# A change to a kernel

A Trainium2 kernel in raw Bass. Each change is traced through the code before it is run; then its result is given, and at the end why.

## The inputs

From the reference program:

~~~python
kernel_name = 'mk_conv_seq_d2_conv_nchw256_57440d'
_drawn_inputs = setup_inputs
def setup_inputs(seed: int = 0):
    np.random.seed(seed)
    _w = jnp.asarray
    def _rec_inputs():
        import jax
        import jax.numpy as jnp
        _gk = jax.random.key(seed)
        x = -0.0002928 + 1 * jax.random.normal(jax.random.fold_in(_gk, 1), (4, 256, 64, 64), jnp.float32)
        return x
    x = _rec_inputs()
    def _L0_conv_setup():
        import jax, jax.numpy as jnp
        import numpy as np
        B, C, W, H = (4, 256, 64, 64)
        D = C // 8
        key = jax.random.key(seed)
        k1, k2, k3, k4, k5 = jax.random.split(key, 5)
        return {'x': jax.random.normal(k1, (B, C, W, H), dtype=jnp.float32), 'q_weight': jax.random.normal(k2, (D, C), dtype=jnp.float32) * 0.05, 'k_weight': jax.random.normal(k3, (D, C), dtype=jnp.float32) * 0.05, 'v_weight': jax.random.normal(k4, (C, C), dtype=jnp.float32) * 0.05, 'gamma': jax.random.normal(k5, (1,), dtype=jnp.float32)}
    _L0_conv_all = _L0_conv_setup()
    _L0_conv_in = {k: v for k, v in _L0_conv_all.items() if k in ('q_weight', 'k_weight', 'v_weight', 'gamma', )}
    del _L0_conv_all
    def _L1_conv_setup():
        import jax, jax.numpy as jnp
        import numpy as np
        key = jax.random.key(seed)
        ks = jax.random.split(key, 6)
        B, C, W, H = (4, 256, 64, 64)
        Ci = C // 8
        s = 0.05
        return {'x': jax.random.normal(ks[0], (B, C, W, H), dtype=jnp.float32), 'wf': jax.random.normal(ks[1], (Ci, C), dtype=jnp.float32) * s, 'bf': jnp.zeros((Ci,), dtype=jnp.float32), 'wg': jax.random.normal(ks[2], (Ci, C), dtype=jnp.float32) * s, 'bg': jnp.zeros((Ci,), dtype=jnp.float32), 'wh': jax.random.normal(ks[3], (Ci, C), dtype=jnp.float32) * s, 'bh': jnp.zeros((Ci,), dtype=jnp.float32), 'wv': jax.random.normal(ks[4], (C, Ci), dtype=jnp.float32) * s, 'bv': jnp.zeros((C,), dtype=jnp.float32), 'gamma': jax.random.normal(ks[5], (1,), dtype=jnp.float32) * 0.1}
    _L1_conv_all = _L1_conv_setup()
    _L1_conv_in = {k: v for k, v in _L1_conv_all.items() if k in ('wf', 'bf', 'wg', 'bg', 'wh', 'bh', 'wv', 'bv', 'gamma', )}
    del _L1_conv_all
    return {
        "x": x,
        "L0_conv_q_weight": _L0_conv_in["q_weight"],
        "L0_conv_k_weight": _L0_conv_in["k_weight"],
        "L0_conv_v_weight": _L0_conv_in["v_weight"],
        "L0_conv_gamma": _L0_conv_in["gamma"],
        "L1_conv_wf": _L1_conv_in["wf"],
        "L1_conv_bf": _L1_conv_in["bf"],
        "L1_conv_wg": _L1_conv_in["wg"],
        "L1_conv_bg": _L1_conv_in["bg"],
        "L1_conv_wh": _L1_conv_in["wh"],
        "L1_conv_bh": _L1_conv_in["bh"],
        "L1_conv_wv": _L1_conv_in["wv"],
        "L1_conv_bv": _L1_conv_in["bv"],
        "L1_conv_gamma": _L1_conv_in["gamma"],
    }
def setup_inputs(seed=0):
    import zlib
    import numpy as np
    out = dict(_drawn_inputs(seed))
    spreads = {'L1_conv_bf': (0.0, 0.8),
     'L1_conv_bg': (0.0, 0.8),
     'L1_conv_bh': (0.0, 0.8),
     'L1_conv_bv': (0.0, 0.8)}
    factors = {'L1_conv_wf': 6.906, 'L1_conv_wg': 6.792, 'L1_conv_wh': 6.804, 'L1_conv_wv': 6.628}
    for name, (base, spread) in spreads.items():
        noise = np.random.default_rng([zlib.crc32(name.encode()), seed]).standard_normal(out[name].shape)
        drawn = base * np.exp(spread * noise) if base else spread * noise
        out[name] = jnp.asarray(drawn.astype(out[name].dtype))
    for name, factor in factors.items():
        out[name] = (out[name] * factor).astype(out[name].dtype)
    return out
~~~

## The kernel

This version passes the check below. Parts that the changes do not touch are left out, as marked.

~~~python
from contextlib import ExitStack
import concourse.bass as bass
from concourse import mybir
F32 = mybir.dt.float32
F32R = mybir.dt.float32r
ALU = mybir.AluOpType
ACT = mybir.ActivationFunctionType
AX = mybir.AxisListType
P = 128
BATCH, C, N, D = 4, 256, 64 * 64, 32
CT = C // P
KT = N // P
QB = 512
NBLK = N // QB
SUB = QB // P
CHUNK = QB
NCH = N // CHUNK
STACK = 3 * D
MAXROW = STACK
KROWS = STACK + 2
HW = 2 * D + 1
L0_POOL = (5, 13, 21, 29)
L1_POOL = (5, 7, 10, 12, 15, 17, 20, 22, 25)
L1_FULL = (8, 18)
L1_HI_DVE = (30, 1)
RING = 8
E_RING = 4
PRIMED = RING
AHEAD = 5
SPLIT_AHEAD = 4
MXSTEPS = 23
LATE = 4
NMX = 3
HI = [["act" if j % 2 == 0 else "dve" for j in range(KT)],
      ["full" if j in L1_FULL else "dve" if j in L1_HI_DVE else "act" for j in range(KT)]]
LO = [["pool" if j in L0_POOL else "dve" for j in range(KT)],
      ["full" if j in L1_FULL else "pool" if j in L1_POOL else "dve" for j in range(KT)]]
def count(kinds, kind, g, j):
    return g * kinds.count(kind) + sum(kinds[t % KT] == kind for t in range(j + 1))
def row_tiles(step):
    return [u for u in range(SUB * NCH) if u * MXSTEPS // (SUB * NCH) == step]
def last_row_step(s):
    return (NCH * s + NCH - 1) * MXSTEPS // (SUB * NCH)
def build(nc, x, wqk, wv, wh, wo, gamma, b_fg, b_h, b_o, out):
    nc.disable_value_cache = True
    with ExitStack() as ctx:
        def sb(name, shape, dt=F32):
            return ctx.enter_context(nc.sbuf_tensor(name, shape, dt))
        def bank(name):
            return ctx.enter_context(nc.psum_tensor(name, [P, QB], F32))
        def sem(name):
            return ctx.enter_context(nc.semaphore(name))
        def sems(name):
            return [sem(f"{name}{layer}") for layer in range(2)]
        x_sb = sb("x_sb", [P, CT, N])
        qs = sb("q_stack", [P, N], F32R)
        ks = sb("k_stack", [P, N], F32R)
        q_now = sb("q_now", [STACK, SUB, P], F32R)
        v_hi = sb("v_hi", [P, KT, C], F32R)
        v_lo = sb("v_lo", [P, KT, C], F32R)
        h_f = sb("h_f", [P, KT, D])
        h_st = sb("h_st", [P, KT, HW], F32R)
        h_full = sb("h_full", [P, len(L1_FULL), HW])
        e_t = sb("e_t", [P, E_RING, QB])
        e_full = sb("e_full", [P, len(L1_FULL), QB])
        p_hi = sb("p_hi", [P, RING, QB], F32R)
        p_lo = sb("p_lo", [P, RING, QB], F32R)
        r_all = sb("r_all", [P, QB])
        o_t = sb("o_t", [P, CT, QB])
        xs = sb("xs", [HW, QB])
        xt = sb("xt", [P, SUB, HW])
# ... lines 72 to 79 left out
        lsum = sb("lsum", [P, SUB])
        linv = sb("linv", [P, SUB])
        r_col = sb("r_col", [P, SUB])
        l1inv = sb("l1inv", [P, SUB])
        l1r = sb("l1r", [P, SUB])
        ident = sb("ident", [P, P])
        wqk_sb = sb("wqk_sb", [P, 2, CT, 2, STACK])
        wv_sb = sb("wv_sb", [P, CT, C])
        wh_sb = sb("wh_sb", [P, CT, D])
        wo_sb = sb("wo_sb", [D, C])
        gam = sb("gam", [P, 2])
        bqk = sb("bqk", [STACK, 2, 2])
        bh_sb = sb("bh_sb", [P, D])
        bo_sb = sb("bo_sb", [P, CT])
        gbo = sb("gbo", [P, CT])
        st = [bank("st0"), bank("st1")]
        mx = [bank(f"mx{i}") for i in range(NMX)]
        acc = [bank("acc0"), bank("acc1")]
        aux = bank("aux")
        w_in, zeroed, ident_ok, gbo_ok = sem("w_in"), sem("zeroed"), sem("ident_ok"), sem("gbo_ok")
        x_in, out_done = [sem(f"x_in{n}") for n in range(NBLK)], sem("out_done")
        qk_psum, qk_hi, qk_lo = sems("qk_psum"), sems("qk_hi"), sems("qk_lo")
        v_psum, v_hi_ok, v_ok = sems("v_psum"), sems("v_hi_ok"), sems("v_ok")
        hf_ok, full_ok = sem("hf_ok"), sem("full_ok")
        q_now_ok = sems("q_now_ok")
# ... lines 105 to 110 left out
        pv_done, acc0_done = sems("pv_done"), sem("acc0_done")
        r_psum, r_ok = sem("r_psum"), sem("r_ok")
        evac, y_ok = [sem("evac_c0"), sem("evac_c1")], sem("y_ok")
        xs_ok, xt_psum, xt_ok, ep_step = sem("xs_ok"), sem("xt_psum"), sem("xt_ok"), sem("ep_step")
        x0_psum, x0_ok, o_psum, o_ok = sem("x0_psum"), sem("x0_ok"), sem("o_psum"), sem("o_ok")
        block = ctx.enter_context(nc.Block())
        ZEROED = 6
        def cols(ib, at=0, n=QB):
            return bass.ds(ib * QB + at, n)
        def e_read(eng, g, j, layer):
            kind = LO[layer][j % KT]
            if kind != "full":
                eng.wait_ge(lo_ok[layer][kind], count(LO[layer], kind, g, j))
        def take_lo(eng, kind, g, j, layer, free):
            if LO[layer][j % KT] != kind:
                return
            by = HI[layer][j % KT]
            eng.wait_ge(hi_ok[layer][by], count(HI[layer], by, g, j))
            if free:
                eng.wait_ge(pv_done[layer], PRIMED + g * KT + j + 1 - RING)
            eng.tensor_tensor(p_lo[:, j % RING, :], e_t[:, j % E_RING, :], p_hi[:, j % RING, :].bitcast(F32),
                              ALU.subtract).then_inc(lo_ok[layer][kind], 1)
        def blocks(eng, body, first_differs):
            if first_differs:
                body(0, True, False)
            with_first = 1 if first_differs else 0
            with eng.Fori(with_first, NBLK - 1) as ib:
                body(ib, False, False)
            body(NBLK - 1, False, True)
        @block.sync
        def _(eng):
            eng.sem_inc(out_done, PRIMED)
            def load(b, n):
                at = slice(n * QB, (n + 1) * QB)
                eng.dma_start(x_sb[:, :, at], x[b].rearrange("(k p) n -> p k n", p=P)[:, :, at])\
                   .then_inc(x_in[n], 16)
            def store(b, ib):
                eng.wait_ge(o_ok, PRIMED + (b * NBLK + ib) * 2 + 2)
                eng.dma_start(out[b].rearrange("(k p) n -> p k n", p=P)[:, :, cols(ib)],
                              o_t[:, :, :]).then_inc(out_done, 16)
            for sbuf, dram in ((wqk_sb[:, :, :, :, :], wqk), (wv_sb[:, :, :], wv), (wh_sb[:, :, :], wh),
                               (wo_sb[:, :], wo), (gam[:, :], gamma), (bh_sb[:, :], b_h),
                               (bo_sb[:, :], b_o), (bqk[:, 1, :], b_fg)):
                eng.dma_start(sbuf, dram).then_inc(w_in, 16)
            for n in range(NBLK):
                load(0, n)
            for b in range(BATCH):
                for n in range(NBLK):
                    store(b, n)
                    if b < BATCH - 1:
                        load(b + 1, n)
            eng.wait_ge(out_done, PRIMED + 16 * BATCH * NBLK)
        @block.gpsimd
        def _(eng):
            eng.sem_inc(y_ok, PRIMED)
            eng.memset(ident[:, :], 0.0).then_inc(ident_ok, 1)
            eng.wait_ge(ident_ok, 1)
            eng.affine_select(out=ident[:, :], in_=ident[:, :], compare_op=ALU.not_equal, fill=1.0,
                              base=0, pattern=[[-1, P]], channel_multiplier=1).then_inc(ident_ok, 1)
            def fill(g, blk, s, layer):
                eng.wait_ge(rows_psum[layer], (g - 1) * SUB * NCH + NCH * (s + 1))
                eng.tensor_copy(q_now[:, s, :], qs[0:STACK, cols(blk, s * P, P)])\
                   .then_inc(q_now_ok[layer], 1)
            def residual(g, ib):
                for c in range(CT):
                    eng.wait_ge(evac[c], PRIMED + g + 1)
                    ins = eng.tensor_tensor(x_sb[:, c, cols(ib)], x_sb[:, c, cols(ib)], o_t[:, c, :], ALU.add)
                ins.then_inc(y_ok, 1)
            with eng.Fori(0, BATCH) as b:
                for layer in range(2):
                    g0 = b * NBLK
                    for j in range(SPLIT_AHEAD):
                        take_lo(eng, "pool", g0, j, layer, False)
                    def body(ib, fills, last):
                        g = g0 + ib
                        for j in range(KT):
                            if not last or j + SPLIT_AHEAD < KT:
                                take_lo(eng, "pool", g, j + SPLIT_AHEAD, layer, True)
                            for s in range(SUB):
                                if fills and j == last_row_step(s) + 1:
                                    fill(g + 2, ib + 2, s, layer)
                        if layer == 0:
                            residual(g, ib)
                    with eng.Fori(0, NBLK - 2) as ib:
                        body(ib, True, False)
                    body(NBLK - 2, False, False)
                    body(NBLK - 1, False, True)
        @block.tensor
        def _(eng):
            def project_qk(g0, n, layer):
                for r in range(2):
                    if n:
                        eng.wait_ge(qk_lo[layer], 2 * (g0 + n - 1) + r + 1)
                    for k in range(CT):
                        mm = eng.matmul(st[r][0:STACK, :], wqk_sb[:, layer, k, r, :],
                                        x_sb[:, k, n * QB:(n + 1) * QB], start=(k == 0), stop=(k == 1))
                    mm.then_inc(qk_psum[layer], 1)
            def project_v(g0, pair):
                if pair >= 2:
                    eng.wait_ge(v_ok[0], 2 * g0 + pair - 1)
                for i in range(2):
                    t = 2 * pair + i
                    for k in range(CT):
                        mm = eng.matmul(acc[pair % 2][:, i * C:(i + 1) * C], x_sb[:, k, t * P:(t + 1) * P],
                                        wv_sb[:, k, :], start=(i == 0 and k == 0), stop=(i == 1 and k == 1),
                                        skip_group_check=True)
                mm.then_inc(v_psum[0], 1)
            def project_h(t):
                half, i = divmod(t, KT // 2)
                for k in range(CT):
                    mm = eng.matmul(acc[half][:, i * D:(i + 1) * D], x_sb[:, k, t * P:(t + 1) * P],
                                    wh_sb[:, k, :], start=(i == 0 and k == 0), stop=(i == KT // 2 - 1 and k == 1),
                                    skip_group_check=True)
                if i == KT // 2 - 1:
                    mm.then_inc(v_psum[1], 1)
            def rows(g, u, s, c, layer, free):
                if free:
                    used = rowsum_ok if layer == 0 else rowmax_ok[1]
                    before = u - NMX if u >= NMX else max(v for v in range(SUB * NCH) if v % NMX == u) - SUB * NCH
                    eng.wait_ge(used, g * SUB * NCH + before + 1)
                eng.matmul(mx[u % NMX][:, :], q_now[:, s, :], ks[0:STACK, c * CHUNK:(c + 1) * CHUNK],
                           start=True, stop=True).then_inc(rows_psum[layer], 1)
            def first_rows(g, c, layer):
                eng.wait_ge(qk_lo[layer], 2 * (g + c) + 2)
                if c == 0:
                    eng.wait_ge(q_now_ok[layer], g * SUB + SUB)
                for s in range(SUB):
                    rows(g, SUB * c + s, s, c, layer, SUB * c + s >= NMX)
            def max_rows(g, s, layer, groups):
                eng.wait_ge(nm_step[layer], 3 * (g * SUB + groups))
                return eng.transpose(aux[0:KROWS, s * P:(s + 1) * P], nm_cols[:, s, :].bitcast(F32), ident[:, :])
            def factor_rows(g):
                eng.wait_ge(l_step, 4 * (g * SUB + SUB))
                for s in range(SUB):
                    mm = eng.transpose(aux[:, s * P:(s + 1) * P], r_col[:, s:s + 1].to_broadcast([P, P]),
                                       ident[:, :])
                mm.then_inc(r_psum, 1)
            def scores_t(g, ib, j, layer, free):
                if j % KT == 0:
                    eng.wait_ge(nm_rows[layer], (g + j // KT) * SUB + SUB)
                if free:
                    eng.wait_ge(exp_ok[layer], g * KT + j - 1)
                eng.matmul(st[j % 2][:, :], ks[0:KROWS, (j % KT) * P:(j % KT + 1) * P],
                           qs[0:KROWS, cols(ib + j // KT)], start=True, stop=True).then_inc(st_psum[layer], 1)
            def sums0(g, j):
                eng.wait_ge(lo_ok[0][LO[0][j]], count(LO[0], LO[0][j], g, j))
                a, b = p_hi[:, j % RING, :], p_lo[:, j % RING, :]
                for c in range(CT):
                    hi, lo = v_hi[:, j, c * P:(c + 1) * P], v_lo[:, j, c * P:(c + 1) * P]
                    if j == 0:
                        eng.wait_ge(evac[c], PRIMED + g)
                    eng.matmul(acc[c][:, :], hi, a, start=(j == 0), stop=False)
                    eng.matmul(acc[c][:, :], lo, a, start=False, stop=False)
                    mm = eng.matmul(acc[c][:, :], hi, b, start=False, stop=(j == KT - 1))
                    if c == 0 and j == KT - 1:
                        mm.then_inc(acc0_done, 1)
                mm.then_inc(pv_done[0], 1)
            def sums1(g, j):
                kind = LO[1][j]
                if kind == "full":
                    eng.wait_ge(exp_ok[1], g * KT + j + 1)
                else:
                    eng.wait_ge(lo_ok[1][kind], count(LO[1], kind, g, j))
                if j == 0:
                    eng.wait_ge(xs_ok, PRIMED + g)
                if kind == "full":
                    terms = [(h_full[:, L1_FULL.index(j), :], e_full[:, L1_FULL.index(j), :])]
                else:
                    terms = [(h_st[:, j, :], p[:, j % RING, :]) for p in (p_hi, p_lo)]
                for n, (h, p) in enumerate(terms):
                    mm = eng.matmul(acc[0][0:HW, :], h, p, start=(j == 0 and n == 0),
                                    stop=(j == KT - 1 and n == len(terms) - 1))
                mm.then_inc(pv_done[1], 1)
            def turn_sums(g):
                eng.wait_ge(xs_ok, PRIMED + g + 1)
                for s in range(SUB):
                    mm = eng.transpose(aux[:, s * HW:(s + 1) * HW], xs[:, s * P:(s + 1) * P], ident[0:HW, 0:HW])
                mm.then_inc(xt_psum, 1)
            def turn_back(g):
                eng.wait_ge(ep_step, 4 * g + 4)
                for s in range(SUB):
                    mm = eng.transpose(aux[0:D, s * P:(s + 1) * P], xn[:, s, :], ident[:, :])
                mm.then_inc(x0_psum, 1)
            def widen(g):
                eng.wait_ge(x0_ok, g + 1)
                for c, to in enumerate((acc[1], aux)):
                    eng.matmul(to[:, :], wo_sb[:, c * P:(c + 1) * P], x0n[:, :], start=True, stop=True)\
                       .then_inc(o_psum, 1)
# ... lines 299 to 301 left out
            eng.wait_ge(ident_ok, 2)
            eng.wait_ge(zeroed, ZEROED)
            with eng.Fori(0, BATCH) as b:
                for layer in range(2):
                    g0 = b * NBLK
                    for n in range(NBLK):
                        if layer == 0:
                            eng.wait_ge(x_in[n], 16 * (b + 1))
                        else:
                            eng.wait_ge(y_ok, PRIMED + g0 + n + 1)
                        project_qk(g0, n, layer)
                        if n:
                            first_rows(g0, n - 1, layer)
                        if layer == 0:
                            project_v(g0, 2 * n)
                            if n == 0:
                                eng.wait_ge(o_ok, PRIMED + 2 * g0)
                            project_v(g0, 2 * n + 1)
                        else:
                            if n % (NBLK // 2) == 0:
                                eng.wait_ge(evac[2 * n // NBLK], PRIMED + g0 + NBLK)
                            for t in range(4 * n, 4 * n + 4):
                                project_h(t)
                    first_rows(g0, NBLK - 1, layer)
                    for s in range(SUB):
                        mm = max_rows(g0, s, layer, SUB)
                    mm.then_inc(nm_rowpsum[layer], SUB)
                    for j in range(AHEAD):
                        if j == AHEAD - 1:
                            eng.wait_ge(v_ok[layer], 2 * g0 + 2 * NBLK if layer == 0 else 2 * b + 2)
                            if layer == 1:
                                eng.wait_ge(full_ok, len(L1_FULL) * (b + 1))
                        scores_t(g0, 0, j, layer, j >= 2)
                    def body(ib, first, last):
                        g = g0 + ib
                        for j in range(KT):
                            if not last or j + AHEAD < KT:
                                scores_t(g, ib, j + AHEAD, layer, True)
                            if not last:
                                for u in row_tiles(j):
                                    if u % NCH == 0:
                                        eng.wait_ge(q_now_ok[layer], (g + 1) * SUB + u // NCH + 1)
                                    rows(g + 1, u, u // NCH, u % NCH, layer, True)
                                for s in range(SUB):
                                    if j == last_row_step(s) + LATE:
                                        if s:
                                            eng.wait_ge(nm_rows[layer], (g + 1) * SUB + s)
                                        elif layer == 0:
                                            eng.wait_ge(r_ok, PRIMED + g + 1)
                                        elif not first:
                                            eng.wait_ge(x0_ok, g)
                                        if layer == 1 and s == 1 and not first:
                                            eng.wait_ge(o_ok, PRIMED + 2 * g)
                                        max_rows(g + 1, s, layer, s + 1).then_inc(nm_rowpsum[layer], 1)
                            if layer == 0:
# ... lines 357 to 371 left out
                        turn_sums(g0 + NBLK - 1)
                        turn_back(g0 + NBLK - 1)
                        widen(g0 + NBLK - 1)
        @block.scalar
        def _(eng):
            def stack_hi(g0, n, layer):
                for r, to in enumerate((qs, ks)):
                    eng.wait_ge(qk_psum[layer], 2 * (g0 + n) + r + 1)
                    eng.activation(to[0:STACK, n * QB:(n + 1) * QB], st[r][0:STACK, :], ACT.Identity,
                                   bias=bqk[:, layer, r:r + 1]).then_inc(qk_hi[layer], 1)
            def first_queries(g, blk, layer):
                if blk == 0:
                    eng.wait_ge(qk_lo[layer], 2 * g + 1)
                else:
                    eng.wait_ge(rows_psum[layer], (g + 1) * SUB * NCH)
                eng.activation(q_now[:, :, :], qs[0:STACK, blk * QB:(blk + 1) * QB].bitcast(F32), ACT.Copy)\
                   .then_inc(q_now_ok[layer], SUB)
            def rowsum(g, u, s, c):
                eng.wait_ge(rowmax_ok[0], g * SUB * NCH + u + 1)
                eng.activation(mx[u % NMX][:, :], mx[u % NMX][:, :], ACT.Exp, bias=negmax[:, s, c:c + 1],
                               accum_out=lpart[:, s, c:c + 1]).then_inc(rowsum_ok, 1)
            def weights(g, s, first):
                eng.wait_ge(nm_step[0], 3 * g * SUB + (SUB if first else 3 * s + 1))
                eng.activation(wgt[:, s, :], negmax[:, s, :], ACT.Exp, scale=-1.0,
                               bias=nm[:, s:s + 1]).then_inc(wgt_ok, 1)
            def put_max_rows(g, blk, s, n, layer):
                eng.wait_ge(nm_rowpsum[layer], g * SUB + s + n)
                eng.activation(qs[MAXROW:KROWS, cols(blk, s * P, n * P)], aux[MAXROW:KROWS, s * P:(s + n) * P],
                               ACT.Copy).then_inc(nm_rows[layer], n)
            def exps(g, j, layer, free):
                eng.wait_ge(st_psum[layer], g * KT + j + 1)
                to = e_t[:, j % E_RING, :]
                if LO[layer][j % KT] == "full":
                    to = e_full[:, L1_FULL.index(j % KT), :]
                elif free:
                    e_read(eng, g, j - E_RING, layer)
                eng.activation(to, st[j % 2][:, :], ACT.Exp).then_inc(exp_ok[layer], 1)
            def hi(g, j, layer, free):
                if HI[layer][j % KT] != "act":
                    return
                eng.wait_ge(exp_ok[layer], g * KT + j + 1)
                if free:
                    eng.wait_ge(pv_done[layer], PRIMED + g * KT + j + 1 - RING)
                eng.activation(p_hi[:, j % RING, :], e_t[:, j % E_RING, :], ACT.Copy)\
                   .then_inc(hi_ok[layer]["act"], 1)
            def put_factors(g):
                eng.wait_ge(r_psum, g + 1)
                eng.wait_ge(evac[1], PRIMED + g)
                eng.activation(r_all[:, :], aux[:, :], ACT.Copy).then_inc(r_ok, 1)
            for done in (r_ok, xs_ok):
                eng.sem_inc(done, PRIMED)
            def h_hi(b, half):
                t = slice(half * KT // 2, (half + 1) * KT // 2)
                eng.wait_ge(hf_ok, 2 * b + half + 1)
                eng.activation(h_st[:, t, 0:D], h_f[:, t, :], ACT.Copy).then_inc(v_hi_ok[1], 1)
            eng.wait_ge(w_in, 16 * 8)
            eng.wait_ge(zeroed, ZEROED)
            with eng.Fori(0, BATCH) as b:
                for layer in range(2):
                    g0 = b * NBLK
                    for n in range(NBLK):
                        stack_hi(g0, n, layer)
                        if n == 0:
                            first_queries(g0, 0, layer)
                        if layer == 0:
                            if n:
                                for s in range(SUB):
                                    rowsum(g0, SUB * (n - 1) + s, s, n - 1)
                            for pair in (2 * n, 2 * n + 1):
                                eng.wait_ge(v_psum[0], 2 * g0 + pair + 1)
                                eng.activation(v_hi[:, 2 * pair:2 * pair + 2, :], acc[pair % 2][:, :], ACT.Copy)\
                                   .then_inc(v_hi_ok[0], 1)
                        elif n == NBLK - 1:
                            h_hi(b, 0)
                    if layer == 0:
                        for s in range(SUB):
                            rowsum(g0, SUB * (NBLK - 1) + s, s, NBLK - 1)
                        for s in range(SUB):
                            weights(g0, s, True)
# ... lines 451 to 458 left out
                    def body(ib, first, last):
# ... lines 460 to 480 left out
                        if layer == 1:
                            eng.wait_ge(pv_done[1], PRIMED + g * KT + KT)
                            eng.activation(xs[:, :], acc[0][0:HW, :], ACT.Copy).then_inc(xs_ok, 1)
                    def take_turned(g):
                        eng.wait_ge(xt_psum, g + 1)
                        eng.activation(xt[:, :, :], aux[:, 0:SUB * HW], ACT.Copy).then_inc(xt_ok, 1)
                    def take_back(g):
                        eng.wait_ge(x0_psum, g + 1)
                        eng.activation(x0n[:, :], aux[0:D, :], ACT.Copy).then_inc(x0_ok, 1)
                    blocks(eng, body, layer == 1)
                    if layer == 1:
                        take_turned(g0 + NBLK - 1)
                        take_back(g0 + NBLK - 1)
        @block.vector
        def _(eng):
            def stack_lo(g0, n, layer):
                for r, (to, at) in enumerate(((qs, D), (ks, 2 * D))):
                    eng.wait_ge(qk_hi[layer], 2 * (g0 + n) + r + 1)
                    part = to[at:at + D, n * QB:(n + 1) * QB]
                    eng.scalar_tensor_tensor(part, st[r][at:at + D, :], bqk[at:at + D, layer, r:r + 1],
                                             part.bitcast(F32), ALU.add, ALU.subtract)\
                       .then_inc(qk_lo[layer], 1)
            def rowmax(g, u, s, c, layer):
                eng.wait_ge(rows_psum[layer], g * SUB * NCH + u + 1)
                eng.tensor_reduce(negmax[:, s, c:c + 1], mx[u % NMX][:, :], AX.X, ALU.max, negate=True)\
                   .then_inc(rowmax_ok[layer], 1)
            def maximum(g, s, n, parts, layer):
                to, done = slice(s, s + n), 3 * (g * SUB + s)
                eng.wait_ge(rowmax_ok[layer], g * SUB * NCH + parts)
                eng.tensor_reduce(nm[:, to], negmax[:, to, :], AX.X, ALU.min).then_inc(nm_step[layer], n)
                eng.wait_ge(nm_step[layer], done + n)
                whole = nm[:, to].rearrange("p (s a) -> p s a", a=1)
                hi, lo = nm_cols[:, to, MAXROW:MAXROW + 1], nm_cols[:, to, MAXROW + 1:KROWS]
                eng.tensor_copy(hi, whole).then_inc(nm_step[layer], n)
                eng.wait_ge(nm_step[layer], done + 2 * n)
                eng.tensor_tensor(lo, whole, hi.bitcast(F32), ALU.subtract).then_inc(nm_step[layer], n)
            def factor(g, s, n, free):
                to, done = slice(s, s + n), 4 * (g * SUB + s)
                eng.wait_ge(wgt_ok, g * SUB + s + n)
                eng.tensor_tensor(wl[:, to, :], wgt[:, to, :], lpart[:, to, :], ALU.mult).then_inc(l_step, n)
                eng.wait_ge(l_step, done + n)
                eng.tensor_reduce(lsum[:, to], wl[:, to, :], AX.X, ALU.add).then_inc(l_step, n)
                eng.wait_ge(l_step, done + 2 * n)
                eng.reciprocal(linv[:, to], lsum[:, to]).then_inc(l_step, n)
                eng.wait_ge(l_step, done + 3 * n)
                if free:
# ... lines 527 to 529 left out
            def split(g, j, layer, free):
                if HI[layer][j % KT] == "dve":
                    eng.wait_ge(exp_ok[layer], g * KT + j + 1)
                    if free:
                        eng.wait_ge(pv_done[layer], PRIMED + g * KT + j + 1 - RING)
                    eng.tensor_copy(p_hi[:, j % RING, :], e_t[:, j % E_RING, :]).then_inc(hi_ok[layer]["dve"], 1)
                take_lo(eng, "dve", g, j, layer, free)
            def take_sums(g):
                eng.wait_ge(r_ok, PRIMED + g + 1)
                for c in range(CT):
                    if c == 0:
                        eng.wait_ge(acc0_done, g + 1)
                        eng.wait_ge(y_ok, PRIMED + g)
                    else:
                        eng.wait_ge(pv_done[0], PRIMED + g * KT + KT)
                    eng.tensor_tensor(o_t[:, c, :], acc[c][:, :], r_all[:, :], ALU.mult).then_inc(evac[c], 1)
            def normalise(g):
                eng.wait_ge(xt_ok, g + 1)
                eng.reciprocal(l1inv[:, :], xt[:, :, 2 * D:HW]).then_inc(ep_step, 1)
                eng.tensor_tensor(xt[:, :, 0:D], xt[:, :, 0:D], xt[:, :, D:2 * D], ALU.add).then_inc(ep_step, 1)
                eng.wait_ge(ep_step, 4 * g + 2)
                eng.tensor_scalar(l1r[:, :], l1inv[:, :], gam[:, 1:2], None, ALU.mult).then_inc(ep_step, 1)
                eng.wait_ge(ep_step, 4 * g + 3)
                eng.tensor_tensor(xn[:, :, :], xt[:, :, 0:D],
                                  l1r[:, :].rearrange("p (s a) -> p s a", a=1).to_broadcast([P, SUB, D]),
                                  ALU.mult).then_inc(ep_step, 1)
            def finish(g, ib):
                eng.wait_ge(out_done, PRIMED + 16 * g)
                for c, at in enumerate((acc[1], aux)):
                    eng.wait_ge(o_psum, 2 * g + c + 1)
                    eng.scalar_tensor_tensor(o_t[:, c, :], at[:, :], gbo[:, c:c + 1], x_sb[:, c, cols(ib)],
                                             ALU.add, ALU.add).then_inc(o_ok, 1)
            for done in (*evac, o_ok):
                eng.sem_inc(done, PRIMED)
            eng.memset(bqk[:, 0, :], 0.0).then_inc(zeroed, 1)
            eng.memset(ks[MAXROW:KROWS, :].bitcast(F32), 1.0).then_inc(zeroed, 1)
            eng.memset(h_st[:, :, 2 * D:HW].bitcast(F32), 1.0).then_inc(zeroed, 1)
            eng.memset(nm_cols[:, :, :].bitcast(F32), 0.0).then_inc(zeroed, 1)
            eng.memset(h_full[:, :, D:2 * D], 0.0).then_inc(zeroed, 1)
            eng.memset(h_full[:, :, 2 * D:HW], 1.0).then_inc(zeroed, 1)
            eng.wait_ge(w_in, 16 * 8)
            eng.wait_ge(zeroed, ZEROED)
            def h_whole(b, half):
                t = slice(half * KT // 2, (half + 1) * KT // 2)
                eng.wait_ge(v_psum[1], 2 * b + half + 1)
                eng.tensor_tensor(h_f[:, t, :], acc[half][:, :].rearrange("p (t d) -> p t d", d=D),
                                  bh_sb[:, :].rearrange("p (a d) -> p a d", a=1).to_broadcast([P, KT // 2, D]),
                                  ALU.add).then_inc(hf_ok, 1)
            def h_lo(b, half):
                t = slice(half * KT // 2, (half + 1) * KT // 2)
                eng.wait_ge(v_hi_ok[1], 2 * b + half + 1)
                eng.tensor_tensor(h_st[:, t, D:2 * D], h_f[:, t, :], h_st[:, t, 0:D].bitcast(F32),
                                  ALU.subtract).then_inc(v_ok[1], 1)
                for i, tile in enumerate(L1_FULL):
                    if tile // (KT // 2) == half:
                        eng.tensor_copy(h_full[:, i, 0:D], h_f[:, tile, :]).then_inc(full_ok, 1)
            eng.tensor_scalar(gbo[:, :], bo_sb[:, :], gam[:, 1:2], None, ALU.mult).then_inc(gbo_ok, 1)
            eng.wait_ge(gbo_ok, 1)
            with eng.Fori(0, BATCH) as b:
                for layer in range(2):
                    g0 = b * NBLK
                    for n in range(NBLK):
                        stack_lo(g0, n, layer)
                        if n:
                            for s in range(SUB):
                                rowmax(g0, SUB * (n - 1) + s, s, n - 1, layer)
                        if layer == 0:
                            for pair in (2 * n, 2 * n + 1):
                                eng.wait_ge(v_hi_ok[0], 2 * g0 + pair + 1)
                                t = slice(2 * pair, 2 * pair + 2)
                                eng.tensor_tensor(v_lo[:, t, :], acc[pair % 2][:, :].rearrange("p (t c) -> p t c", t=2),
                                                  v_hi[:, t, :].bitcast(F32), ALU.subtract).then_inc(v_ok[0], 1)
                        elif n == NBLK // 2:
                            h_whole(b, 0)
                    for s in range(SUB):
                        rowmax(g0, SUB * (NBLK - 1) + s, s, NBLK - 1, layer)
                    maximum(g0, 0, SUB, SUB * NCH, layer)
                    if layer == 0:
                        factor(g0, 0, SUB, False)
# ... lines 609 to 639 left out
def kernel(x, L0_conv_q_weight, L0_conv_k_weight, L0_conv_v_weight, L0_conv_gamma,
           L1_conv_wf, L1_conv_bf, L1_conv_wg, L1_conv_bg, L1_conv_wh, L1_conv_bh,
           L1_conv_wv, L1_conv_bv, L1_conv_gamma):
    import numpy as np
    from concourse import bacc
    from concourse.bass_utils import run_bass_kernel_spmd
    x = np.asarray(x)
    by_channel = lambda w: np.asarray(w).T.reshape(CT, P, -1)
    three = lambda w: np.concatenate([by_channel(w)] * 3, axis=-1)
    wqk = np.stack([np.stack([three(q), three(k)], axis=2)
                    for q, k in ((L0_conv_q_weight, L0_conv_k_weight), (L1_conv_wf, L1_conv_wg))])
    row = lambda v: np.broadcast_to(np.asarray(v), (P, np.asarray(v).size))
    arrays = {
        "x": x.reshape(BATCH, C, N),
        "wqk": wqk.transpose(2, 0, 1, 3, 4),
        "wv": by_channel(L0_conv_v_weight).transpose(1, 0, 2),
        "wh": by_channel(L1_conv_wh).transpose(1, 0, 2),
        "wo": np.asarray(L1_conv_wv).T,
        "gamma": np.concatenate([row(L0_conv_gamma), row(L1_conv_gamma)], axis=1),
        "b_fg": np.stack([np.concatenate([np.asarray(v)] * 3) for v in (L1_conv_bf, L1_conv_bg)], axis=1),
        "b_h": row(L1_conv_bh),
        "b_o": np.asarray(L1_conv_bv).reshape(CT, P).T,
    }
    arrays = {f"in_{n}": np.ascontiguousarray(a) for n, a in arrays.items()}
    nc = bacc.Bacc("TRN2", target_bir_lowering=False, num_devices=1)
    args = [nc.dram_tensor(n, a.shape, mybir.dt.from_np(a.dtype), kind="ExternalInput").ap()
            for n, a in arrays.items()]
    out = nc.dram_tensor("out", (BATCH, C, N), F32, kind="ExternalOutput").ap()
# ... lines 668 to 671 left out
~~~

## The check

Each version is built for the chip and then run in the instruction-level simulator with its race detector on. The run must end, and the outputs must be finite and agree with the reference within bounds. A version can fail by a data race, a semaphore race, a deadlock, NaN or inf, wrong values, a read of memory that it has not written, or a refusal by the build. The simulator fills memory that was never written with NaN and refuses most reads of bytes that still belong to an earlier tile. The race detector takes semaphore waits and drains, with what follows from them, as order. Queue order serves between TensorE's matmuls and transposes, except in the row-tile case below; on another engine it does not order a compute instruction's write after an earlier compute instruction's read, whatever the distance. It also counts as data races, when nothing orders them, two engines on one PSUM bank and 32-partition quadrant, reads included; two matmuls from different row tiles of one tiling mode into one bank and quadrant; and two Pool instructions in which different Q7 cores both read or both write the same 16 partitions, the cores being counted from each operand's start partition. A wait on an engine's compute instruction covers its earlier compute instructions. Most reads of SBUF or PSUM bytes last written under another tensor's name are refused, padding included.

## Change 1, to the kernel above

~~~diff
--- before.py
+++ after.py
@@ -20,8 +20,8 @@
 KROWS = STACK + 2
 HW = 2 * D + 1
 L0_POOL = (5, 13, 21, 29)
-L1_POOL = (5, 7, 10, 12, 15, 17, 20, 22, 25)
-L1_FULL = (8, 18)
+L1_POOL = (4, 6, 9, 11, 13, 15, 17, 20, 22, 24, 26, 28, 31)
+L1_FULL = (7, 14, 21, 25)
 L1_HI_DVE = (30, 1)
 RING = 8
 E_RING = 4
@@ -62,7 +62,7 @@
         h_st = sb("h_st", [P, KT, HW], F32R)
         h_full = sb("h_full", [P, len(L1_FULL), HW])
         e_t = sb("e_t", [P, E_RING, QB])
-        e_full = sb("e_full", [P, len(L1_FULL), QB])
+        e_full = sb("e_full", [P, 2, QB])
         p_hi = sb("p_hi", [P, RING, QB], F32R)
         p_lo = sb("p_lo", [P, RING, QB], F32R)
         r_all = sb("r_all", [P, QB])
@@ -83,12 +83,12 @@
         l1inv = sb("l1inv", [P, SUB])
         l1r = sb("l1r", [P, SUB])
         ident = sb("ident", [P, P])
-        wqk_sb = sb("wqk_sb", [P, 2, CT, 2, STACK])
+        wqk_sb = sb("wqk_sb", [P, 2, CT, 2 * D])
         wv_sb = sb("wv_sb", [P, CT, C])
         wh_sb = sb("wh_sb", [P, CT, D])
         wo_sb = sb("wo_sb", [D, C])
         gam = sb("gam", [P, 2])
-        bqk = sb("bqk", [STACK, 2, 2])
+        bqk = sb("bqk", [2 * D, 2])
         bh_sb = sb("bh_sb", [P, D])
         bo_sb = sb("bo_sb", [P, CT])
         gbo = sb("gbo", [P, CT])
@@ -148,9 +148,9 @@
                 eng.wait_ge(o_ok, PRIMED + (b * NBLK + ib) * 2 + 2)
                 eng.dma_start(out[b].rearrange("(k p) n -> p k n", p=P)[:, :, cols(ib)],
                               o_t[:, :, :]).then_inc(out_done, 16)
-            for sbuf, dram in ((wqk_sb[:, :, :, :, :], wqk), (wv_sb[:, :, :], wv), (wh_sb[:, :, :], wh),
+            for sbuf, dram in ((wqk_sb[:, :, :, :], wqk), (wv_sb[:, :, :], wv), (wh_sb[:, :, :], wh),
                                (wo_sb[:, :], wo), (gam[:, :], gamma), (bh_sb[:, :], b_h),
-                               (bo_sb[:, :], b_o), (bqk[:, 1, :], b_fg)):
+                               (bo_sb[:, :], b_o), (bqk[:, 1:2], b_fg)):
                 eng.dma_start(sbuf, dram).then_inc(w_in, 16)
             for n in range(NBLK):
                 load(0, n)
@@ -198,13 +198,12 @@
         @block.tensor
         def _(eng):
             def project_qk(g0, n, layer):
-                for r in range(2):
-                    if n:
-                        eng.wait_ge(qk_lo[layer], 2 * (g0 + n - 1) + r + 1)
-                    for k in range(CT):
-                        mm = eng.matmul(st[r][0:STACK, :], wqk_sb[:, layer, k, r, :],
-                                        x_sb[:, k, n * QB:(n + 1) * QB], start=(k == 0), stop=(k == 1))
-                    mm.then_inc(qk_psum[layer], 1)
+                if n > 1:
+                    eng.wait_ge(qk_lo[layer], 2 * (g0 + n - 1))
+                for k in range(CT):
+                    mm = eng.matmul(st[n % 2][0:2 * D, :], wqk_sb[:, layer, k, :],
+                                    x_sb[:, k, n * QB:(n + 1) * QB], start=(k == 0), stop=(k == 1))
+                mm.then_inc(qk_psum[layer], 1)
             def project_v(g0, pair):
                 if pair >= 2:
                     eng.wait_ge(v_ok[0], 2 * g0 + pair - 1)
@@ -230,12 +229,12 @@
                     eng.wait_ge(used, g * SUB * NCH + before + 1)
                 eng.matmul(mx[u % NMX][:, :], q_now[:, s, :], ks[0:STACK, c * CHUNK:(c + 1) * CHUNK],
                            start=True, stop=True).then_inc(rows_psum[layer], 1)
-            def first_rows(g, c, layer):
-                eng.wait_ge(qk_lo[layer], 2 * (g + c) + 2)
-                if c == 0:
-                    eng.wait_ge(q_now_ok[layer], g * SUB + SUB)
-                for s in range(SUB):
-                    rows(g, SUB * c + s, s, c, layer, SUB * c + s >= NMX)
+            def first_row(g, c, s, layer):
+                if s == 0:
+                    eng.wait_ge(qk_lo[layer], 2 * (g + c) + 2)
+                    if c == 0:
+                        eng.wait_ge(q_now_ok[layer], g * SUB + SUB)
+                rows(g, SUB * c + s, s, c, layer, SUB * c + s >= NMX)
             def max_rows(g, s, layer, groups):
                 eng.wait_ge(nm_step[layer], 3 * (g * SUB + groups))
                 return eng.transpose(aux[0:KROWS, s * P:(s + 1) * P], nm_cols[:, s, :].bitcast(F32), ident[:, :])
@@ -274,7 +273,7 @@
                 if j == 0:
                     eng.wait_ge(xs_ok, PRIMED + g)
                 if kind == "full":
-                    terms = [(h_full[:, L1_FULL.index(j), :], e_full[:, L1_FULL.index(j), :])]
+                    terms = [(h_full[:, L1_FULL.index(j), :], e_full[:, L1_FULL.index(j) % 2, :])]
                 else:
                     terms = [(h_st[:, j, :], p[:, j % RING, :]) for p in (p_hi, p_lo)]
                 for n, (h, p) in enumerate(terms):
@@ -310,19 +309,19 @@
                         else:
                             eng.wait_ge(y_ok, PRIMED + g0 + n + 1)
                         project_qk(g0, n, layer)
-                        if n:
-                            first_rows(g0, n - 1, layer)
-                        if layer == 0:
-                            project_v(g0, 2 * n)
-                            if n == 0:
-                                eng.wait_ge(o_ok, PRIMED + 2 * g0)
-                            project_v(g0, 2 * n + 1)
-                        else:
-                            if n % (NBLK // 2) == 0:
-                                eng.wait_ge(evac[2 * n // NBLK], PRIMED + g0 + NBLK)
-                            for t in range(4 * n, 4 * n + 4):
-                                project_h(t)
-                    first_rows(g0, NBLK - 1, layer)
+                        for s in range(SUB):
+                            if n:
+                                first_row(g0, n - 1, s, layer)
+                            if layer == 0 and s % 2 == 0:
+                                if n == 0 and s == 2:
+                                    eng.wait_ge(o_ok, PRIMED + 2 * g0)
+                                project_v(g0, 2 * n + s // 2)
+                            if layer == 1:
+                                if s == 0 and n % (NBLK // 2) == 0:
+                                    eng.wait_ge(evac[2 * n // NBLK], PRIMED + g0 + NBLK)
+                                project_h(4 * n + s)
+                    for s in range(SUB):
+                        first_row(g0, NBLK - 1, s, layer)
                     for s in range(SUB):
                         mm = max_rows(g0, s, layer, SUB)
                     mm.then_inc(nm_rowpsum[layer], SUB)
@@ -375,10 +374,13 @@
         @block.scalar
         def _(eng):
             def stack_hi(g0, n, layer):
-                for r, to in enumerate((qs, ks)):
-                    eng.wait_ge(qk_psum[layer], 2 * (g0 + n) + r + 1)
-                    eng.activation(to[0:STACK, n * QB:(n + 1) * QB], st[r][0:STACK, :], ACT.Identity,
-                                   bias=bqk[:, layer, r:r + 1]).then_inc(qk_hi[layer], 1)
+                for r, (to, twice) in enumerate(((qs, (0, 2)), (ks, (0, 1)))):
+                    for i, at in enumerate(twice):
+                        if i == 0 and r == 0:
+                            eng.wait_ge(qk_psum[layer], g0 + n + 1)
+                        eng.activation(to[at * D:(at + 1) * D, n * QB:(n + 1) * QB],
+                                       st[n % 2][r * D:(r + 1) * D, :], ACT.Identity,
+                                       bias=bqk[r * D:(r + 1) * D, layer:layer + 1]).then_inc(qk_hi[layer], 1)
             def first_queries(g, blk, layer):
                 if blk == 0:
                     eng.wait_ge(qk_lo[layer], 2 * g + 1)
@@ -402,7 +404,10 @@
                 eng.wait_ge(st_psum[layer], g * KT + j + 1)
                 to = e_t[:, j % E_RING, :]
                 if LO[layer][j % KT] == "full":
-                    to = e_full[:, L1_FULL.index(j % KT), :]
+                    i = L1_FULL.index(j)
+                    if i >= 2:
+                        eng.wait_ge(pv_done[1], PRIMED + g * KT + L1_FULL[i - 2] + 1)
+                    to = e_full[:, i % 2, :]
                 elif free:
                     e_read(eng, g, j - E_RING, layer)
                 eng.activation(to, st[j % 2][:, :], ACT.Exp).then_inc(exp_ok[layer], 1)
@@ -434,14 +439,15 @@
                         if n == 0:
                             first_queries(g0, 0, layer)
                         if layer == 0:
-                            if n:
-                                for s in range(SUB):
+                            for s in range(SUB):
+                                if n:
                                     rowsum(g0, SUB * (n - 1) + s, s, n - 1)
-                            for pair in (2 * n, 2 * n + 1):
-                                eng.wait_ge(v_psum[0], 2 * g0 + pair + 1)
-                                eng.activation(v_hi[:, 2 * pair:2 * pair + 2, :], acc[pair % 2][:, :], ACT.Copy)\
-                                   .then_inc(v_hi_ok[0], 1)
-                        elif n == NBLK - 1:
+                                if s % 2 == 0:
+                                    pair = 2 * n + s // 2
+                                    eng.wait_ge(v_psum[0], 2 * g0 + pair + 1)
+                                    eng.activation(v_hi[:, 2 * pair:2 * pair + 2, :], acc[pair % 2][:, :], ACT.Copy)\
+                                       .then_inc(v_hi_ok[0], 1)
+                        if layer == 1 and n == NBLK - 1:
                             h_hi(b, 0)
                     if layer == 0:
                         for s in range(SUB):
@@ -495,11 +501,11 @@
         def _(eng):
             def stack_lo(g0, n, layer):
                 for r, (to, at) in enumerate(((qs, D), (ks, 2 * D))):
-                    eng.wait_ge(qk_hi[layer], 2 * (g0 + n) + r + 1)
-                    part = to[at:at + D, n * QB:(n + 1) * QB]
-                    eng.scalar_tensor_tensor(part, st[r][at:at + D, :], bqk[at:at + D, layer, r:r + 1],
-                                             part.bitcast(F32), ALU.add, ALU.subtract)\
-                       .then_inc(qk_lo[layer], 1)
+                    eng.wait_ge(qk_hi[layer], 4 * (g0 + n) + 2 * r + 2)
+                    here, cut = slice(r * D, (r + 1) * D), slice(n * QB, (n + 1) * QB)
+                    same = to[0:D, cut] if r == 0 else to[D:2 * D, cut]
+                    eng.scalar_tensor_tensor(to[at:at + D, cut], st[n % 2][here, :], bqk[here, layer:layer + 1],
+                                             same.bitcast(F32), ALU.add, ALU.subtract).then_inc(qk_lo[layer], 1)
             def rowmax(g, u, s, c, layer):
                 eng.wait_ge(rows_psum[layer], g * SUB * NCH + u + 1)
                 eng.tensor_reduce(negmax[:, s, c:c + 1], mx[u % NMX][:, :], AX.X, ALU.max, negate=True)\
@@ -561,7 +567,7 @@
                                              ALU.add, ALU.add).then_inc(o_ok, 1)
             for done in (*evac, o_ok):
                 eng.sem_inc(done, PRIMED)
-            eng.memset(bqk[:, 0, :], 0.0).then_inc(zeroed, 1)
+            eng.memset(bqk[:, 0:1], 0.0).then_inc(zeroed, 1)
             eng.memset(ks[MAXROW:KROWS, :].bitcast(F32), 1.0).then_inc(zeroed, 1)
             eng.memset(h_st[:, :, 2 * D:HW].bitcast(F32), 1.0).then_inc(zeroed, 1)
             eng.memset(nm_cols[:, :, :].bitcast(F32), 0.0).then_inc(zeroed, 1)
@@ -590,16 +596,16 @@
                     g0 = b * NBLK
                     for n in range(NBLK):
                         stack_lo(g0, n, layer)
-                        if n:
-                            for s in range(SUB):
+                        for s in range(SUB):
+                            if n:
                                 rowmax(g0, SUB * (n - 1) + s, s, n - 1, layer)
-                        if layer == 0:
-                            for pair in (2 * n, 2 * n + 1):
+                            if layer == 0 and s % 2 == 0:
+                                pair = 2 * n + s // 2
+                                t = slice(2 * pair, 2 * pair + 2)
                                 eng.wait_ge(v_hi_ok[0], 2 * g0 + pair + 1)
-                                t = slice(2 * pair, 2 * pair + 2)
                                 eng.tensor_tensor(v_lo[:, t, :], acc[pair % 2][:, :].rearrange("p (t c) -> p t c", t=2),
                                                   v_hi[:, t, :].bitcast(F32), ALU.subtract).then_inc(v_ok[0], 1)
-                        elif n == NBLK // 2:
+                        if layer == 1 and n == NBLK // 2:
                             h_whole(b, 0)
                     for s in range(SUB):
                         rowmax(g0, SUB * (NBLK - 1) + s, s, NBLK - 1, layer)
@@ -645,18 +651,17 @@
     from concourse.bass_utils import run_bass_kernel_spmd
     x = np.asarray(x)
     by_channel = lambda w: np.asarray(w).T.reshape(CT, P, -1)
-    three = lambda w: np.concatenate([by_channel(w)] * 3, axis=-1)
-    wqk = np.stack([np.stack([three(q), three(k)], axis=2)
+    wqk = np.stack([np.concatenate([by_channel(q), by_channel(k)], axis=2)
                     for q, k in ((L0_conv_q_weight, L0_conv_k_weight), (L1_conv_wf, L1_conv_wg))])
     row = lambda v: np.broadcast_to(np.asarray(v), (P, np.asarray(v).size))
     arrays = {
         "x": x.reshape(BATCH, C, N),
-        "wqk": wqk.transpose(2, 0, 1, 3, 4),
+        "wqk": wqk.transpose(2, 0, 1, 3),
         "wv": by_channel(L0_conv_v_weight).transpose(1, 0, 2),
         "wh": by_channel(L1_conv_wh).transpose(1, 0, 2),
         "wo": np.asarray(L1_conv_wv).T,
         "gamma": np.concatenate([row(L0_conv_gamma), row(L1_conv_gamma)], axis=1),
-        "b_fg": np.stack([np.concatenate([np.asarray(v)] * 3) for v in (L1_conv_bf, L1_conv_bg)], axis=1),
+        "b_fg": np.concatenate([np.asarray(L1_conv_bf), np.asarray(L1_conv_bg)])[:, None],
         "b_h": row(L1_conv_bh),
         "b_o": np.asarray(L1_conv_bv).reshape(CT, P).T,
     }
~~~

### Trace

1. The diff in order.
- `L1_POOL` grows to 13 tiles, 4 to 31. `L1_FULL` becomes (7, 14, 21, 25).
- `e_full` keeps 2 slots, no longer one per full tile.
- `wqk_sb` becomes [P, 2, CT, 64] and `bqk` [64, 2], with matching DMAs, memset and host arrays.
- `project_qk` writes one 64-row product into `st[n % 2]`. `qk_psum` rises by 1 per n.
- `first_rows` becomes `first_row`, interleaved with `project_v`/`project_h`. ACT and DVE loops are reordered alike.
- `sums1` and `exps` index `e_full` modulo 2, with a new `pv_done[1]` wait.
- `stack_hi` writes four 32-row copies per n (`qk_hi` +4). `stack_lo` reads a different row group than it writes.

2. Host layout. `by_channel(q)` is (2,128,32). Concatenation on axis 2 gives (2,128,64), the stack (2,2,128,64), and transpose (2,0,1,3) gives (128,2,2,64), which matches `wqk_sb`. Columns 0:32 are q and 32:64 are k. `b_fg` is (64,1), f then g, into `bqk[:, 1:2]`. Column 0 is zeroed, so layer 0 has no bias. Memset and DMA touch different bytes. ACT and DVE wait for `w_in` and `zeroed`. The layout agrees.

3. Stack contents. Before, `qs` ended as [hi, lo, hi] and `ks` as [hi, hi, lo]. Now q-hi goes to groups 0 and 2 and k-hi to groups 0 and 1. DVE writes q-lo at rows 32:64 from `same = to[0:D, cut]`, and k-lo at 64:96 from `to[D:2 * D, cut]`. Each source holds the rounded hi value. All 96 rows are written each n, so the values are the same.

4. Are the operands legal? For r=1, ACT reads PSUM partitions 32:64 and writes 0:32, then 32:64; all starts are multiples of 32 and all counts 32. In `stack_lo` the SBUF inputs are `bqk[here]` and `same`: both start at 0 for r=0 and at 32 for r=1. The Trainium skill's VectorE page says the back end refuses `scalar_tensor_tensor` when the SBUF inputs' start partitions differ; here they match. Only the output moves. There is one SBUF tensor input besides the pointer scalar, so the hang rule's two-tensor case does not arise.

5. Is there a bank clash on `st[n % 2]` between ACT and DVE? DVE r=0 waits `qk_hi >= 4*(g0+n)+2`, both q copies done, and reads quadrant 0. ACT may then be reading quadrant 1 for k. The PSUM page lets different quadrants of one bank be accessed together. DVE r=1 waits +4, after all ACT reads. No clash.

6. PE reuse of `st`. At n=2, g0=0, the wait is `qk_lo >= 2`, both lo parts of n=0; at n=7 it is `>= 12`, n=5 complete, the last user of `st[1]`. n=0 and n=1 have no wait. Their banks were last read by the previous layer's exps of tiles 30 and 31. PE's last sums waited for lo of tile 31, which follows its hi, which follows its exp. In layer 1 that lo is now Pool's, and `take_lo` waits `hi_ok` "act" for tile 31, after exp(31) on ACT. Both are covered. `qk_psum` counts g0+n+1, one per product, as `stack_hi` waits.

7. Could old `qs`/`ks` data be overwritten while read? ACT waits `qk_psum`, whose matmul follows PE's earlier scores and rows. DVE waits `qk_hi`. Pool's earlier `fill` reads reach PE through `q_now_ok`. `first_queries` waits `qk_lo >= 2g+1`, whose DVE instruction waited for both q-hi copies, so rows 0:96 are ready.

8. `e_full`, two slots. Tiles 7 and 21 use slot 0; 14 and 25 use slot 1. Exp(21) waits `pv_done[1] >= 8 + 32g + 8`, the sums of tile 7; exp(25) waits 8+32g+15, tile 14. What of tile 7 of the next block against tile 21 of this one, with no wait when i < 2? ACT ends each layer-1 body with `eng.wait_ge(pv_done[1], PRIMED + g * KT + KT)`, before that exp in queue order. That is a real wait and covers both slots. Can exp(25) hang? PE issues score 25 in trip 20, after sums(19), so tile 14 is done. Score 21 comes in trip 16, after tile 7.

9. `L1_FULL.index(j)` dropped the modulo. `body` is partly left out; a call past 31 would fault only for j of 39 or more, and scores run only 5 ahead, to 36. Tiles 32 to 36 map to 0 to 4, none full.

10. The `e_t` ring skips its wait when tile j-4 is full. Exp(11) overwrites tile 3 (DVE lo), and exp(9) earlier waited DVE's lo of 5, covering 3. Exp(18) overwrites tile 10 (DVE), and exp(16) waited lo of 12 (DVE). Exp(29), with 25 and 21 both full, overwrites tile 17 (Pool); exp(28) waited Pool's lo of 24. A wait covers the engine's earlier instructions, so all three close.

11. Pool's new tiles. Tile 4 is taken in trip 0, beyond the preamble 0..3. Its `pv_done` wait is met at once at the layer's start, but `hi_ok` of tile 4 follows exp(4), hence a PE score issued after layer 0's sums, which frees the `p_lo` slot. Tile 31 is taken at j=27, inside the last-body guard. `fill` runs in trips 6, 11, 17, 23, after lo of 10, 15, 21, 27; only 15 belongs to Pool. Its score goes out in PE trip 10, before that trip's rows, so no cycle shows.

12. `full_ok`: tiles 7, 14 fall in half 0 and 21, 25 in half 1, four per batch, matching `len(L1_FULL) * (b + 1)`. `h_full` and its ones and zeros memsets size themselves. SBUF: +1040 bytes for `h_full`, −2048 for `wqk_sb`.

13. Interleaving, layer 0, n=1. PE: qk, row 0, v(2), row 1, row 2, v(3), row 3. ACT: stack, sum 0, v 2, sums 1 and 2, v 3, sum 3; DVE matches. Row 3 waits rowsum 0, already reachable. v(2) waits `v_ok` of pair 0, from n=0. At n=7 the order is the same with u=24..27. For n=0 the `o_ok` wait still precedes pair 1. In layer 1, evac waits precede tiles 0 and 16, and rows land in `mx`, leaving the open `acc` group alone. `h_whole(b, 0)` at n=4 needs tile 15, issued at n=3.

14. No fault found. The riskiest new access is exp(g, 7) into an `e_full` slot last read by tile 21 of the previous block, closed by the `pv_done[1]` wait before the `xs` copy. The remaining doubt is the left-out part of `body` and the partition-shifting ACT copies. The forecast is a pass.

Verdict before the run: it passes the check (chance of passing: 86 in 100).

### Result

The version passed the check.

## Why change 1 passed

A near version failed with a data race:

~~~text
PsumBankConflict: PSUM bank conflict (core 0): DVE READ(st0) and the earlier Activation READ(st0) both use PSUM bank 0, partitions 0-31, and nothing orders them: the earlier instruction is Activation instruction #2 and engine DVE is only synchronized with Activation instructions through #1.
Prior Instruction I-8455 : ACT Activation out=[dt.float32r@q_stack_set+262144:[[4096, 32], [1, 512]]] in=[dt.float32@st0_set:[[512, 32], [1, 512]], dt.float32@bqk_set:[[2, 32], [1, 1]], 1, 0] func=ActivationFunctionType.Identity  update:S[qk_hi0]++1
[cut]
~~~

From that version to this one:

~~~diff
--- before.py
+++ after.py
@@ -502,9 +502,7 @@
             def stack_lo(g0, n, layer):
                 for r, (to, at) in enumerate(((qs, D), (ks, 2 * D))):
-                    eng.wait_ge(qk_hi[layer], 4 * (g0 + n) + 2 * r + 1)
+                    eng.wait_ge(qk_hi[layer], 4 * (g0 + n) + 2 * r + 2)
                     here, cut = slice(r * D, (r + 1) * D), slice(n * QB, (n + 1) * QB)
                     same = to[0:D, cut] if r == 0 else to[D:2 * D, cut]
-                    if r == 1:
-                        eng.wait_ge(qk_hi[layer], 4 * (g0 + n) + 4)
                     eng.scalar_tensor_tensor(to[at:at + D, cut], st[n % 2][here, :], bqk[here, layer:layer + 1],
                                              same.bitcast(F32), ALU.add, ALU.subtract).then_inc(qk_lo[layer], 1)
~~~

The easiest place to break was PSUM sharing between ACT and DVE in the new projection. `stack_hi` now makes two ACT copies from the same `st[n % 2]` rows, for q into `qs` groups 0 and 2, then for k into `ks` groups 0 and 1, and each adds 1 to `qk_hi`. `stack_lo` then reads the same rows on DVE. The line that keeps them apart is `eng.wait_ge(qk_hi[layer], 4 * (g0 + n) + 2 * r + 2)`: for r=0 it waits for both q copies, for r=1 for all four.

The near version waited `+ 2 * r + 1`, so for r=0 one q copy sufficed. The message shows this: DVE was synchronized with Activation through #1, while Activation instruction #2, which reads `st0` partitions 0-31, was unordered. Its offset 262144 in `q_stack` is row 64 (64 × 4096), the second q copy. For r=1 that version had an extra wait of +4, so only r=0 was open.

The deciding rule is the check's: two engines on one PSUM bank and 32-partition quadrant, reads included. The PSUM page reports the same collision on trn2, ScalarE-read with VectorE-read included. While DVE handles q in quadrant 0, ACT may read k in quadrant 1, which that page allows.

The trace in hindsight. The forecast was right. Step 5 decided it: "both q copies done" is the condition the near version lacked.

Step 10's list is complete: exp(11), exp(18) and exp(29), four tiles after full tiles 7, 14 and 25, are the ones that write `e_t` with the wait skipped. Exp(25) comes four tiles after full tile 21, but it is full itself, so it takes the first branch of `exps`, never reaches `e_read` and writes `e_full`. Step 12 has one false number: `h_full` grows from 2 to 4 tiles of 65 floats, which is +520 bytes per partition; 1040 is its new size. The slip changes nothing in the verdict, since `wqk_sb` gives back 2048. 

Step 8's slot argument rests on the printed tail of the scalar `body`; its hang argument, which needs the place of the sums in the tensor `body`, and steps 9, 10 and 14 also touch the left-out part. The pass settles, for the simulator and build, the doubts about that part and the partition-shifting ACT copies.

To carry over. When a PSUM tile gains a second reader copy on one engine, recount the semaphore threshold of the other engine's read so that it covers every copy from that bank and quadrant, not only the first.
